# Rework of the modulation-vector computation in the preparation phase: one row product per section, then a spread through the identity

A Trainium2 kernel in raw Bass, reviewed for correctness before it was run.

## The reference

~~~python
import numpy as np
import jax
import jax.numpy as jnp
def _softmax(x, axis=-1):
    return jax.nn.softmax(x, axis=axis)
def _gelu(x):
    return jax.nn.gelu(x, approximate=True)
def _silu(x):
    return jax.nn.silu(x)
def _sigmoid(x):
    return jax.nn.sigmoid(x)
def _layernorm(x, axis=-1, eps=1e-05):
    m = jnp.mean(x, axis=axis, keepdims=True)
    v = jnp.var(x, axis=axis, keepdims=True)
    return (x - m) / jnp.sqrt(v + eps)
def _scatter_add(tgt, idx, src, axis=0):
    return tgt.at[idx].add(src)
def _segment_sum(src, seg, n):
    return jax.ops.segment_sum(src, seg, n)
kernel_name = 'mk_adaln_d2_jaxref_r4_15f364'
def setup_inputs(seed: int=0):
    np.random.seed(seed)
    _w = jnp.asarray
    def _L0_attn_setup():
        import jax, jax.numpy as jnp
        import numpy as np
        B, S, D_MODEL, D_STATE = (4, 512, 512, 64)
        C = 8.0
        SURPRISE_TEMP = 1.0
        RMS_EPS = 1e-06
        def _l2norm(x, eps=1e-12):
            n = jnp.sqrt(jnp.sum(x * x, axis=-1, keepdims=True))
            return x / jnp.maximum(n, eps)
        key = jax.random.key(seed)
        ks = jax.random.split(key, 9)
        std = 0.02
        return {'x': jax.random.normal(ks[0], (B, S, D_MODEL), dtype=jnp.float32), 'Wk': jax.random.normal(ks[1], (D_STATE, D_MODEL), dtype=jnp.float32) * std, 'Wv': jax.random.normal(ks[2], (D_STATE, D_MODEL), dtype=jnp.float32) * std, 'Wq': jax.random.normal(ks[3], (D_STATE, D_MODEL), dtype=jnp.float32) * std, 'Wa_w': jax.random.normal(ks[4], (D_STATE, D_MODEL), dtype=jnp.float32) * std, 'Wa_b': jnp.zeros((D_STATE,), dtype=jnp.float32), 'lam': jax.random.uniform(ks[5], (D_STATE,), dtype=jnp.float32, minval=4.0, maxval=9.0), 'norm_w': jnp.ones((D_STATE,), dtype=jnp.float32), 'Wo': jax.random.normal(ks[6], (D_MODEL, D_STATE), dtype=jnp.float32) * std}
    _L0_attn_in = _L0_attn_setup()
    def _L0_ffn_setup():
        import jax, jax.numpy as jnp
        import numpy as np
        GROUP_SIZE = 64
        def ternary_quant(w_fp32, g=GROUP_SIZE):
            w = w_fp32.astype(jnp.bfloat16)
            w_g = w.reshape(-1, g)
            scale = jnp.clip(jnp.mean(jnp.abs(w_g), axis=-1, keepdims=True), 1e-08, None)
            q = jnp.clip(jnp.round(w_g / scale), -1, 1)
            w_hat = (q * scale).reshape(w.shape)
            return w + jax.lax.stop_gradient(w_hat - w)
        def rms_norm(x):
            eps = jnp.finfo(x.dtype).eps.astype(jnp.float32)
            xf = x.astype(jnp.float32)
            inv = jax.lax.rsqrt(jnp.mean(xf * xf, axis=-1, keepdims=True) + eps)
            return (xf * inv).astype(x.dtype)
        key = jax.random.key(seed)
        k1, k2, k3 = jax.random.split(key, 3)
        B, S, D = (2, 512, 512)
        H = 4 * D
        x = jax.random.normal(k1, (B, S, D), dtype=jnp.float32).astype(jnp.bfloat16)
        w_gate_up = jax.random.normal(k2, (2 * H, D), dtype=jnp.float32) * 0.02
        w_proj = jax.random.normal(k3, (D, H), dtype=jnp.float32) * 0.02
        return {'x': x, 'w_gate_up': w_gate_up, 'w_proj': w_proj}
    _L0_ffn_in = _L0_ffn_setup()
    _L0_c = _w((lambda *s: np.random.randn(*s).astype(np.float32) * 0.05)(2, 512))
    _L0_wmod = _w((lambda *s: np.random.randn(*s).astype(np.float32) * 0.05)(512, 6 * 512) * 512 ** (-0.5))
    def _L1_attn_setup():
        import jax, jax.numpy as jnp
        import numpy as np
        NEG_INF = -1e+38
        def _wkv_scan(time_decay, time_first, key, value):
            B, S, D = key.shape
            w = -jnp.exp(time_decay)
            def step(carry, kv):
                num, den, mx = carry
                k, v = kv
                m_out = jnp.maximum(mx, k + time_first)
                e1 = jnp.exp(mx - m_out)
                e2 = jnp.exp(k + time_first - m_out)
                out = (e1 * num + e2 * v) / (e1 * den + e2)
                m_new = jnp.maximum(mx + w, k)
                e1 = jnp.exp(mx + w - m_new)
                e2 = jnp.exp(k - m_new)
                return ((e1 * num + e2 * v, e1 * den + e2, m_new), out)
            init = (jnp.zeros((B, D), jnp.float32), jnp.zeros((B, D), jnp.float32), jnp.full((B, D), NEG_INF, jnp.float32))
            kv = (jnp.moveaxis(key, 1, 0), jnp.moveaxis(value, 1, 0))
            _, out = jax.lax.scan(step, init, kv)
            return jnp.moveaxis(out, 0, 1)
        key = jax.random.key(seed)
        ks = jax.random.split(key, 10)
        B, S, H = (4, 512, 512)
        D = H
        return {'hidden': jax.random.normal(ks[0], (B, S, H), jnp.float32), 'time_decay': jax.random.normal(ks[1], (D,), jnp.float32), 'time_first': jax.random.normal(ks[2], (D,), jnp.float32), 'time_mix_key': jax.random.uniform(ks[3], (1, 1, H), jnp.float32), 'time_mix_value': jax.random.uniform(ks[4], (1, 1, H), jnp.float32), 'time_mix_receptance': jax.random.uniform(ks[5], (1, 1, H), jnp.float32), 'Wk': jax.random.normal(ks[6], (D, H), jnp.float32) / np.sqrt(H), 'Wv': jax.random.normal(ks[7], (D, H), jnp.float32) / np.sqrt(H), 'Wr': jax.random.normal(ks[8], (D, H), jnp.float32) / np.sqrt(H), 'Wo': jax.random.normal(ks[9], (H, D), jnp.float32) / np.sqrt(D)}
    _L1_attn_in = _L1_attn_setup()
    def _L1_ffn_setup():
        import jax, jax.numpy as jnp
        import numpy as np
        DIM = 512
        HID = 1408
        ZERO_POINT = 128.0
        def _qlinear(x, wq, scale):
            W = (wq.astype(jnp.float32) - ZERO_POINT) * scale[:, None]
            return jnp.einsum('bsd,hd->bsh', x, W)
        key = jax.random.key(seed)
        ks = jax.random.split(key, 7)
        B, S = (4, 512)
        sg = jax.random.uniform(ks[1], (HID,)) * (0.02 / np.sqrt(DIM)) + 0.0001
        su = jax.random.uniform(ks[3], (HID,)) * (0.02 / np.sqrt(DIM)) + 0.0001
        sd = jax.random.uniform(ks[5], (DIM,)) * (0.02 / np.sqrt(HID)) + 0.0001
        return {'x': jax.random.normal(ks[0], (B, S, DIM), dtype=jnp.float32), 'wq_gate': jax.random.randint(ks[2], (HID, DIM), 0, 64, dtype=jnp.int32), 's_gate': sg, 'wq_up': jax.random.randint(ks[4], (HID, DIM), 0, 64, dtype=jnp.int32), 's_up': su, 'wq_down': jax.random.randint(ks[6], (DIM, HID), 0, 64, dtype=jnp.int32), 's_down': sd}
    _L1_ffn_in = _L1_ffn_setup()
    _L1_c = _w((lambda *s: np.random.randn(*s).astype(np.float32) * 0.05)(2, 512))
    _L1_wmod = _w((lambda *s: np.random.randn(*s).astype(np.float32) * 0.05)(512, 6 * 512) * 512 ** (-0.5))
    _d = {'L0_attn_x': _L0_attn_in['x'], 'L0_attn_Wk': _L0_attn_in['Wk'], 'L0_attn_Wv': _L0_attn_in['Wv'], 'L0_attn_Wq': _L0_attn_in['Wq'], 'L0_attn_Wa_w': _L0_attn_in['Wa_w'], 'L0_attn_Wa_b': _L0_attn_in['Wa_b'], 'L0_attn_lam': _L0_attn_in['lam'], 'L0_attn_norm_w': _L0_attn_in['norm_w'], 'L0_attn_Wo': _L0_attn_in['Wo'], 'L0_ffn_w_gate_up': _L0_ffn_in['w_gate_up'], 'L0_ffn_w_proj': _L0_ffn_in['w_proj'], 'L0_c': _L0_c, 'L0_wmod': _L0_wmod, 'L1_attn_time_decay': _L1_attn_in['time_decay'], 'L1_attn_time_first': _L1_attn_in['time_first'], 'L1_attn_time_mix_key': _L1_attn_in['time_mix_key'], 'L1_attn_time_mix_value': _L1_attn_in['time_mix_value'], 'L1_attn_time_mix_receptance': _L1_attn_in['time_mix_receptance'], 'L1_attn_Wk': _L1_attn_in['Wk'], 'L1_attn_Wv': _L1_attn_in['Wv'], 'L1_attn_Wr': _L1_attn_in['Wr'], 'L1_attn_Wo': _L1_attn_in['Wo'], 'L1_ffn_wq_gate': _L1_ffn_in['wq_gate'], 'L1_ffn_s_gate': _L1_ffn_in['s_gate'], 'L1_ffn_wq_up': _L1_ffn_in['wq_up'], 'L1_ffn_s_up': _L1_ffn_in['s_up'], 'L1_ffn_wq_down': _L1_ffn_in['wq_down'], 'L1_ffn_s_down': _L1_ffn_in['s_down'], 'L1_c': _L1_c, 'L1_wmod': _L1_wmod}
    _x0 = _d['L0_attn_x']
    _d['L0_attn_x'] = jax.random.normal(jax.random.fold_in(jax.random.key(seed), 1), (2, 1024, 512), dtype=_x0.dtype)
    del _x0
    return _d
def reference(L0_attn_x, L0_attn_Wk, L0_attn_Wv, L0_attn_Wq, L0_attn_Wa_w, L0_attn_Wa_b, L0_attn_lam, L0_attn_norm_w, L0_attn_Wo, L0_ffn_w_gate_up, L0_ffn_w_proj, L0_c, L0_wmod, L1_attn_time_decay, L1_attn_time_first, L1_attn_time_mix_key, L1_attn_time_mix_value, L1_attn_time_mix_receptance, L1_attn_Wk, L1_attn_Wv, L1_attn_Wr, L1_attn_Wo, L1_ffn_wq_gate, L1_ffn_s_gate, L1_ffn_wq_up, L1_ffn_s_up, L1_ffn_wq_down, L1_ffn_s_down, L1_c, L1_wmod):
    def _L0_attn_ref(x, Wk, Wv, Wq, Wa_w, Wa_b, lam, norm_w, Wo):
        import jax, jax.numpy as jnp
        import numpy as np
        B, S, D_MODEL, D_STATE = (4, 512, 512, 64)
        C = 8.0
        SURPRISE_TEMP = 1.0
        RMS_EPS = 1e-06
        def _l2norm(x, eps=1e-12):
            n = jnp.sqrt(jnp.sum(x * x, axis=-1, keepdims=True))
            return x / jnp.maximum(n, eps)
        b, s, _ = x.shape
        d = Wk.shape[0]
        k = _l2norm(x @ Wk.T)
        v = x @ Wv.T
        q = _l2norm(x @ Wq.T)
        r = jax.nn.sigmoid(x @ Wa_w.T + Wa_b)
        log_a = jnp.log(jax.nn.sigmoid(lam) + 1e-08)
        alpha = jnp.exp(C * r * log_a)
        def step(H, inp):
            k_t, v_t, q_t, a_t = inp
            pred = jnp.einsum('bk,bkv->bv', q_t, H)
            err = jnp.sum((v_t - pred) ** 2, axis=-1, keepdims=True)
            surprise = jax.nn.sigmoid(err / (SURPRISE_TEMP + 1e-06))
            kH = jnp.einsum('bk,bkv->bv', k_t, H)
            delta = k_t[:, :, None] * (v_t - kH)[:, None, :]
            a = a_t[:, :, None]
            H = a * H + (1.0 - a) * (surprise[:, :, None] * delta)
            y_t = jnp.einsum('bk,bkv->bv', q_t, H)
            return (H, y_t)
        H0 = jnp.zeros((b, d, d), dtype=x.dtype)
        xs = (jnp.swapaxes(k, 0, 1), jnp.swapaxes(v, 0, 1), jnp.swapaxes(q, 0, 1), jnp.swapaxes(alpha, 0, 1))
        _, ys = jax.lax.scan(step, H0, xs)
        y = jnp.swapaxes(ys, 0, 1)
        yf = y.astype(jnp.float32)
        yn = yf * jax.lax.rsqrt(jnp.mean(yf * yf, axis=-1, keepdims=True) + RMS_EPS)
        yn = (yn * norm_w).astype(y.dtype)
        return yn @ Wo.T
    def _L0_ffn_ref(x, w_gate_up, w_proj):
        import jax, jax.numpy as jnp
        import numpy as np
        GROUP_SIZE = 64
        def ternary_quant(w_fp32, g=GROUP_SIZE):
            w = w_fp32.astype(jnp.bfloat16)
            w_g = w.reshape(-1, g)
            scale = jnp.clip(jnp.mean(jnp.abs(w_g), axis=-1, keepdims=True), 1e-08, None)
            q = jnp.clip(jnp.round(w_g / scale), -1, 1)
            w_hat = (q * scale).reshape(w.shape)
            return w + jax.lax.stop_gradient(w_hat - w)
        def rms_norm(x):
            eps = jnp.finfo(x.dtype).eps.astype(jnp.float32)
            xf = x.astype(jnp.float32)
            inv = jax.lax.rsqrt(jnp.mean(xf * xf, axis=-1, keepdims=True) + eps)
            return (xf * inv).astype(x.dtype)
        wq_gu = ternary_quant(w_gate_up)
        gu = jnp.einsum('bsd,hd->bsh', x, wq_gu)
        gate, up = jnp.split(gu, 2, axis=-1)
        h = jax.nn.silu(gate) * up
        hn = rms_norm(h)
        wq_p = ternary_quant(w_proj)
        return jnp.einsum('bsh,dh->bsd', hn, wq_p)
    def _L1_attn_ref(hidden, time_decay, time_first, time_mix_key, time_mix_value, time_mix_receptance, Wk, Wv, Wr, Wo):
        import jax, jax.numpy as jnp
        import numpy as np
        NEG_INF = -1e+38
        def _wkv_scan(time_decay, time_first, key, value):
            B, S, D = key.shape
            w = -jnp.exp(time_decay)
            def step(carry, kv):
                num, den, mx = carry
                k, v = kv
                m_out = jnp.maximum(mx, k + time_first)
                e1 = jnp.exp(mx - m_out)
                e2 = jnp.exp(k + time_first - m_out)
                out = (e1 * num + e2 * v) / (e1 * den + e2)
                m_new = jnp.maximum(mx + w, k)
                e1 = jnp.exp(mx + w - m_new)
                e2 = jnp.exp(k - m_new)
                return ((e1 * num + e2 * v, e1 * den + e2, m_new), out)
            init = (jnp.zeros((B, D), jnp.float32), jnp.zeros((B, D), jnp.float32), jnp.full((B, D), NEG_INF, jnp.float32))
            kv = (jnp.moveaxis(key, 1, 0), jnp.moveaxis(value, 1, 0))
            _, out = jax.lax.scan(step, init, kv)
            return jnp.moveaxis(out, 0, 1)
        shifted = jnp.pad(hidden, ((0, 0), (1, 0), (0, 0)))[:, :-1]
        xk = hidden * time_mix_key + shifted * (1.0 - time_mix_key)
        xv = hidden * time_mix_value + shifted * (1.0 - time_mix_value)
        xr = hidden * time_mix_receptance + shifted * (1.0 - time_mix_receptance)
        k = jnp.einsum('bsh,dh->bsd', xk, Wk)
        v = jnp.einsum('bsh,dh->bsd', xv, Wv)
        r = jax.nn.sigmoid(jnp.einsum('bsh,dh->bsd', xr, Wr))
        rwkv = _wkv_scan(time_decay, time_first, k, v)
        return jnp.einsum('bsd,hd->bsh', r * rwkv, Wo)
    def _L1_ffn_ref(x, wq_gate, s_gate, wq_up, s_up, wq_down, s_down):
        import jax, jax.numpy as jnp
        import numpy as np
        DIM = 512
        HID = 1408
        ZERO_POINT = 128.0
        def _qlinear(x, wq, scale):
            W = (wq.astype(jnp.float32) - ZERO_POINT) * scale[:, None]
            return jnp.einsum('bsd,hd->bsh', x, W)
        gate = _qlinear(x, wq_gate, s_gate)
        gate = jax.nn.silu(gate)
        up = _qlinear(x, wq_up, s_up)
        return _qlinear(gate * up, wq_down, s_down)
    x = L0_attn_x
    mod = (_silu(L0_c) @ L0_wmod).reshape(L0_c.shape[0], 6, 1, -1)
    sa, ca, ga, sb, cb, gb = (mod[:, 0], mod[:, 1], mod[:, 2], mod[:, 3], mod[:, 4], mod[:, 5])
    ga = (2 * (ga >= 0) - 1) * jnp.maximum(jnp.abs(ga), 0.25)
    gb = (2 * (gb >= 0) - 1) * jnp.maximum(jnp.abs(gb), 0.25)
    h = _layernorm(x, axis=-1) * (1 + ca) + sa
    x = x + ga * _L0_attn_ref(h, L0_attn_Wk, L0_attn_Wv, L0_attn_Wq, L0_attn_Wa_w, L0_attn_Wa_b, L0_attn_lam, L0_attn_norm_w, L0_attn_Wo)
    h = _layernorm(x, axis=-1) * (1 + cb) + sb
    x = x + gb * _L0_ffn_ref(h, L0_ffn_w_gate_up, L0_ffn_w_proj)
    mod = (_silu(L1_c) @ L1_wmod).reshape(L1_c.shape[0], 6, 1, -1)
    sa, ca, ga, sb, cb, gb = (mod[:, 0], mod[:, 1], mod[:, 2], mod[:, 3], mod[:, 4], mod[:, 5])
    ga = (2 * (ga >= 0) - 1) * jnp.maximum(jnp.abs(ga), 0.25)
    gb = (2 * (gb >= 0) - 1) * jnp.maximum(jnp.abs(gb), 0.25)
    h = _layernorm(x, axis=-1) * (1 + ca) + sa
    x = x + ga * _L1_attn_ref(h, L1_attn_time_decay, L1_attn_time_first, L1_attn_time_mix_key, L1_attn_time_mix_value, L1_attn_time_mix_receptance, L1_attn_Wk, L1_attn_Wv, L1_attn_Wr, L1_attn_Wo)
    h = _layernorm(x, axis=-1) * (1 + cb) + sb
    x = x + gb * _L1_ffn_ref(h, L1_ffn_wq_gate, L1_ffn_s_gate, L1_ffn_wq_up, L1_ffn_s_up, L1_ffn_wq_down, L1_ffn_s_down)
    return x
_drawn_inputs = setup_inputs
def setup_inputs(seed=0):
    import zlib
    import numpy as np
    out = dict(_drawn_inputs(seed))
    spreads = {'L0_attn_Wa_b': (0.0, 2.0), 'L0_attn_norm_w': (1.0, 0.6)}
    factors = {'L0_attn_Wa_w': 7.257,
     'L1_attn_time_first': 2.684,
     'L1_attn_time_mix_key': 3.815,
     'L1_attn_time_mix_receptance': 4.474,
     'L1_ffn_s_gate': 8.0,
     'L1_ffn_s_up': 8.0,
     'L1_ffn_s_down': 8.0}
    for name, (base, spread) in spreads.items():
        noise = np.random.default_rng([zlib.crc32(name.encode()), seed]).standard_normal(out[name].shape)
        drawn = base * np.exp(spread * noise) if base else spread * noise
        out[name] = jnp.asarray(drawn.astype(out[name].dtype))
    for name, factor in factors.items():
        out[name] = (out[name] * factor).astype(out[name].dtype)
    return out
~~~

## The kernel before

This version passed the check below.

Parts that the change does not touch are left out, as marked.

~~~python
from contextlib import ExitStack
import concourse.bass as bass
from concourse import mybir
F32 = mybir.dt.float32
BF16 = mybir.dt.bfloat16
F16 = mybir.dt.float16
I32 = mybir.dt.int32
ALU = mybir.AluOpType
ACT = mybir.ActivationFunctionType
AX = mybir.AxisListType
P = 128
B, S, D = 2, 1024, 512
KD = D // P
NS = 64
TG = 512
NJ = TG // P
NG = B * S // TG
GB = S // TG
NT = B * S // P
NC = S // P
H0 = 2048
H1 = 1408
M0, M1 = H0 // P, H1 // P
GROUP = 64
MID = P // 2 - 1
REFINE = 5
SETTLED = 4e-12
SPAN = 2.3e17
HS = 16.0
NSCALE = 64.0
EPS_LN, EPS_RMS0, EPS_F32 = 1e-5, 1e-6, 1.1920928955078125e-07
SURPRISE = 1.0 + 1e-6
NEG_INF = -1e38
class Count:
    def __init__(self, eng, sem, start=0):
        self.eng, self.sem, self.start, self.n = eng, sem, start, 0
    def did(self, ins):
        ins.then_inc(self.sem, 1)
        self.n += 1
    def settle(self):
        self.eng.wait_ge(self.sem, self.start + self.n)
    def link(self, ins):
        self.did(ins)
        self.settle()
def prime(eng, *sems):
    for s in sems:
        eng.sem_inc(s, 1)
def each_group_ahead(eng, body):
    with eng.Fori(0, NG - 2) as g:
        body(g, 2)
    body(NG - 2, 1)
    body(NG - 1, 0)
def each_group(eng, body, steps=NG):
    with eng.Fori(0, steps - 1) as g:
        body(g, True)
    body(steps - 1, False)
def prepare(nc, dram, keep, ctx):
    MS = 4
    def sb(name, shape, dt):
        return ctx.enter_context(nc.sbuf_tensor(name, shape, dt))
    def pb(name, shape, dt=F32):
        return ctx.enter_context(nc.psum_tensor(name, shape, dt))
    def sem(name):
        return ctx.enter_context(nc.semaphore(name))
    ident, ones, cum, half, mask = keep["ident"], keep["ones"], keep["cum"], keep["half"], keep["mask"]
    groupmean = keep["groupmean"]
    cT = sb("cT", [P, 2, KD, B], F32)
    csilu = sb("csilu", [P, 2, KD, B], F32)
    ctmp = sb("ctmp", [P, 2, KD, B], F32)
    cbc = sb("cbc", [P, 2, KD, B, P], F32)
    wmod = sb("wmod", [P, MS, KD, D], F32)
    gmag = sb("gmag", [P, D], F32)
    gsgn = sb("gsgn", [P, D], F32)
    sdown = sb("sdown", [P, D], F32)
    lam = sb("lam", [P, NS], F32)
    sgu = sb("sgu", [P, 2, M1], F32)
    decay = sb("decay", [P, KD], F32)
    ps = [pb(f"prep_ps{i}", [P, D]) for i in range(2)]
    params_in, c_in = sem("params_in"), sem("c_in")
    wmod_in = [sem(f"wmod_in{i}") for i in range(MS)]
    kept_in, rows_in = sem("kept_in"), sem("rows_in")
    consts, gmean_ready = sem("consts"), sem("gmean_ready")
    c_tanh, c_silu = sem("c_tanh"), sem("c_silu")
    mod_ps, mod_out = sem("mod_ps"), sem("mod_out")
    lam_exp, lam_sig, lam_ln = sem("lam_exp"), sem("lam_sig"), sem("lam_ln")
    dve_steps, decay_exp = sem("dve_steps"), sem("decay_exp")
    sections = [(la, j) for la in range(2) for j in range(6)]
    KIND = {0: 0, 1: 1, 3: 2, 4: 3}
    block = ctx.enter_context(nc.Block())
    @block.sync
    def _(sp):
        for la in range(2):
            sp.dma_start(cT[:, la], dram[f"c{la}"].rearrange("(k p) b -> p k b", p=P)).then_inc(c_in, 16)
        for n, (la, j) in enumerate(sections):
            if n >= MS:
                sp.wait_ge(mod_ps, (n - MS) + 1 + sum(jj in (2, 5) for _, jj in sections[:n - MS + 1]))
            sp.dma_start(wmod[:, n % MS], dram[f"wmod{la}"][:, j * D:(j + 1) * D]
                         .rearrange("(k p) n -> p k n", p=P)).then_inc(wmod_in[n % MS], 16)
        sp.dma_start(keep["w4"][:], dram["w4"].rearrange("(k p) n -> p k n", p=P)).then_inc(kept_in, 16)
        sp.dma_start(keep["wo0"][:], dram["wo0"]).then_inc(kept_in, 16)
        sp.wait_ge(kept_in, 32)
    @block.gpsimd
    def _(pool):
        params = [(lam[:], dram["lam"].partition_broadcast(P)), (keep["bab"][:], dram["wab"].partition_broadcast(P)),
                  (sdown[:], dram["sdown"].partition_broadcast(P)),
                  (keep["normw"][:], dram["normw"].rearrange("(p a) -> p a", a=1)),
                  (sgu[:, 0], dram["sgate"]),
                  (sgu[:, 1], dram["sup"]),
                  (decay[:], dram["decay"]),
                  (keep["first"][:], dram["first"]),
                  (keep["mix"][:], dram["mix"])]
        for dst, src in params:
            pool.dma_start(dst, src).then_inc(params_in, 16)
        nc.gpsimd.memset(ident[:], 0.0).then_inc(consts, 1)
        nc.gpsimd.memset(ones[:], 1.0).then_inc(consts, 1)
        nc.gpsimd.memset(groupmean[:], 1.0 / GROUP).then_inc(consts, 1)
        nc.gpsimd.memset(mask[:], 0.5).then_inc(consts, 1)
        pool.wait_ge(consts, 4)
        nc.gpsimd.affine_select(out=ident[:], in_=ident[:], compare_op=ALU.not_equal, fill=1.0, base=0,
                                pattern=[[-1, P]], channel_multiplier=1).then_inc(consts, 1)
        nc.gpsimd.affine_select(out=half[:, 0:1], in_=ones[:, 0:1], compare_op=ALU.is_ge, fill=0.0, base=MID,
                                pattern=[[0, 1]], channel_multiplier=-1).then_inc(consts, 1)
        nc.gpsimd.affine_select(out=half[:, 1:2], in_=ones[:, 0:1], compare_op=ALU.is_gt, fill=0.0, base=-MID,
                                pattern=[[0, 1]], channel_multiplier=1).then_inc(consts, 1)
        nc.gpsimd.affine_select(out=cum[:], in_=ones[:], compare_op=ALU.is_ge, fill=0.0, base=0,
                                pattern=[[1, P]], channel_multiplier=-1).then_inc(consts, 1)
        nc.gpsimd.affine_select(out=mask[:, 0:2], in_=mask[:, 0:2], compare_op=ALU.is_gt, fill=0.0, base=0,
                                pattern=[[0, 2], [1, P]], channel_multiplier=-1).then_inc(consts, 1)
        nc.gpsimd.affine_select(out=mask[:, 2], in_=mask[:, 2], compare_op=ALU.is_ge, fill=0.0, base=0,
                                pattern=[[1, P]], channel_multiplier=-1).then_inc(consts, 1)
        nc.gpsimd.affine_select(out=groupmean[:, 0:GROUP], in_=groupmean[:, 0:GROUP], compare_op=ALU.is_gt,
                                fill=0.0, base=GROUP, pattern=[[0, GROUP]], channel_multiplier=-1).then_inc(gmean_ready, 1)
        nc.gpsimd.affine_select(out=groupmean[:, GROUP:P], in_=groupmean[:, GROUP:P], compare_op=ALU.is_ge,
                                fill=0.0, base=-GROUP, pattern=[[0, GROUP]], channel_multiplier=1).then_inc(gmean_ready, 1)
    @block.scalar
    def _(act):
        act.wait_ge(c_in, 32)
        nc.scalar.activation(ctmp[:], cT[:], ACT.Tanh, scale=0.5).then_inc(c_tanh, 1)
        act.wait_ge(params_in, 16 * 9)
        nc.scalar.activation(lam[:], lam[:], ACT.Exp, scale=-1.0).then_inc(lam_exp, 1)
        nc.scalar.activation(decay[:], decay[:], ACT.Exp).then_inc(decay_exp, 1)
        act.wait_ge(lam_sig, 3)
        nc.scalar.activation(lam[:], lam[:], ACT.Ln).then_inc(lam_ln, 1)
        for g in range(2):
            act.dma_start(keep["x_first"][:, g], dram["x"][g * TG:(g + 1) * TG, :].rearrange("(j p) d -> p j d", p=P)
                          ).then_inc(rows_in, 16)
        act.wait_ge(rows_in, 32)
    @block.tensor
    def _(pe):
        pe.wait_ge(c_silu, 2)
        n_out = 0
        for n, (la, j) in enumerate(sections):
            pe.wait_ge(wmod_in[n % MS], 16 * (n // MS + 1))
            for b in ([None] if j in KIND else range(B)):
                if n_out >= 2:
                    pe.wait_ge(mod_out, n_out - 1)
                dst = ps[n_out % 2]
                if b is None:
                    for f in range(KD):
                        for k in range(KD):
                            mm = nc.tensor.matmul(dst[:, f * B:(f + 1) * B], wmod[:, n % MS, k, f * P:(f + 1) * P],
                                                  csilu[:, la, k, :], start=(k == 0), stop=(k == KD - 1))
                else:
                    for k in range(KD):
                        mm = nc.tensor.matmul(dst[:], cbc[:, la, k, b, :], wmod[:, n % MS, k, :],
                                              start=(k == 0), stop=(k == KD - 1))
                mm.then_inc(mod_ps, 1)
                n_out += 1
        pe.wait_ge(gmean_ready, 2)
    @block.vector
    def _(dve):
        c = Count(dve, dve_steps)
        dve.wait_ge(c_tanh, 1)
        dve.wait_ge(c_in, 32)
        c.link(nc.vector.scalar_tensor_tensor(ctmp[:], ctmp[:], 1.0, cT[:], ALU.add, ALU.mult))
        nc.vector.tensor_scalar(csilu[:], ctmp[:], 0.5, None, ALU.mult).then_inc(c_silu, 1)
        dve.wait_ge(c_silu, 1)
        nc.vector.tensor_copy(cbc[:].rearrange("p l k b n -> p (l k b) n"),
                              csilu[:].rearrange("p l k (b o) -> p (l k b) o", o=1).broadcast_to([P, 2 * KD * B, P])
                              ).then_inc(c_silu, 1)
        dve.wait_ge(lam_exp, 1)
        c.link(nc.vector.tensor_scalar(lam[:], lam[:], 1.0, None, ALU.add))
        nc.vector.reciprocal(lam[:], lam[:]).then_inc(lam_sig, 1)
        dve.wait_ge(lam_sig, 1)
        nc.vector.tensor_scalar(lam[:], lam[:], 1e-8, None, ALU.add).then_inc(lam_sig, 2)
        dve.wait_ge(lam_ln, 1)
        nc.vector.tensor_scalar(keep["loga4"][:], lam[:], 4.0, None, ALU.mult).then_inc(dve_steps, 1)
        c.n += 1
        dve.wait_ge(decay_exp, 1)
        c.did(nc.vector.tensor_scalar(keep["wdecay"][:], decay[:], -1.0, None, ALU.mult))
        dve.wait_ge(params_in, 16 * 9)
        dve.wait_ge(consts, 10)
        c.did(nc.vector.tensor_scalar(cum[:], cum[:], half[:, 0:1], None, ALU.subtract))
        c.did(nc.vector.tensor_scalar(keep["sgate1"][:], sgu[:, 0], 0.5 / HS, None, ALU.mult))
        c.did(nc.vector.scalar_tensor_tensor(keep["sgu1"][:], sgu[:, 0], 0.5 / HS / HS, sgu[:, 1], ALU.mult, ALU.mult))
        n_out = 0
        for n, (la, j) in enumerate(sections):
            for b in ([None] if j in KIND else range(B)):
                dve.wait_ge(mod_ps, n_out + 1)
                src = ps[n_out % 2]
                if b is None:
                    kind = KIND[j]
                    dst = keep["modv"][:, la * 4 + kind].rearrange("p f b -> p (f b)")
                    one, scale = (1.0 if kind in (1, 3) else 0.0), (HS if kind >= 2 else 1.0)
                    nc.vector.tensor_scalar(dst, src[:, 0:KD * B], one, scale, ALU.add, ALU.mult).then_inc(mod_out, 1)
                else:
                    c.link(nc.vector.tensor_scalar(gsgn[:], src[:], 0.0, 2.0, ALU.is_ge, ALU.mult))
                    c.link(nc.vector.scalar_tensor_tensor(gmag[:], gsgn[:], -1.0, src[:], ALU.add, ALU.mult))
                    c.link(nc.vector.tensor_scalar(gmag[:], gmag[:], 0.25, None, ALU.max))
                    gate = keep["gates"][:, 2 * la + (j == 5), b]
                    last = nc.vector.scalar_tensor_tensor(gate, gsgn[:], -1.0, gmag[:], ALU.add, ALU.mult)
                    c.link(last)
                    if (la, j) == (1, 5):
                        last = nc.vector.scalar_tensor_tensor(gate, gate, 1.0 / NSCALE, sdown[:], ALU.mult, ALU.mult)
                    else:
                        last = nc.vector.tensor_scalar(gate, gate, {(0, 2): 1.0, (0, 5): 1.0 / NSCALE, (1, 2): 0.5}[la, j],
                                                       None, ALU.mult)
                    last.then_inc(mod_out, 1)
                n_out += 1
def scan_inputs(nc, dram, keep, scan, ctx):
    def sb(name, shape, dt=F32):
        return ctx.enter_context(nc.sbuf_tensor(name, shape, dt))
    def pb(name, shape, dt=F32):
        return ctx.enter_context(nc.psum_tensor(name, shape, dt))
    def sem(name):
        return ctx.enter_context(nc.semaphore(name))
# ... lines 227 to 234 left out
    power = sb("power_in", [P, 2 * NJ])
    z, la = sb("gate_z", [P, NJ, NS]), sb("log_alpha", [P, NJ, NS])
    up, upin, down = (sb(n, [P, NJ, NS]) for n in ("up", "upin", "down"))
    lprev, be = upin, z
# ... lines 239 to 241 left out
    eh = scan["eh"]
    pt = [pb(f"in_t{i}", [P, TG]) for i in range(2)]
    pp = pb("in_proj", [P, NJ, 4 * NS])
    pc = pb("in_cum", [P, TG])[:, 0:NJ * NS].rearrange("p (j d) -> p j d", d=NS)
    pe_sum = pb("in_sum", [P, TG])[0:NS, 0:2 * NJ].rearrange("p (j k) -> p j k", k=2)
    pl = [pb(f"in_l{i}", [P, TG]) for i in range(2)]
    x_in, ln_steps, xn_ready = sem("x_in"), sem("ln_steps"), sem("xn_ready")
    t_full, h_ready, proj = sem("t_full"), sem("h_ready"), sem("proj")
# ... lines 250 to 257 left out
    LN, SHORT = 14, 5
    CODES = keep["wi"].shape[2]
    CUT = CODES // 3
# ... lines 261 to 278 left out
    def _(dve):
        prime(dve, tilde_ready, v_out, l_out)
        def norm_stats(c, x):
# ... lines 282 to 287 left out
            c.settle()
            nc.vector.tensor_scalar(var[:], mv[:, :, 1], EPS_LN, None, ALU.add).then_inc(var_ready, 1)
        def norm_rows(c, g, x):
            dve.wait_ge(rstd_ready, g + 1)
# ... lines 292 to 301 left out
        def group(g, ahead):
            c = Count(dve, ln_steps, g * LN + c0.n - (0 if ahead else LN - SHORT))
            def convert(i):
                nc.vector.tensor_scalar(keep["wi"][:, bass.ds(g, 1), i * CUT:(i + 1) * CUT].rearrange("p o n -> p (o n)"),
                                        codes[:, i * CUT:(i + 1) * CUT], 128.0, None, ALU.subtract).then_inc(codes_out, 1)
            dve.wait_ge(proj, g + 1 + 1)
            nc.vector.tensor_tensor(z[:], pp[:, :, 3 * NS:], keep["bab"][:].unsqueeze(1).broadcast_to([P, NJ, NS]),
                                    ALU.add).then_inc(z_ready, 1)
            nc.vector.tensor_copy(scan["v"][:, bass.ds(g * NJ, NJ)], pp[:, :, 2 * NS:3 * NS]).then_inc(v_out, 1)
            dve.wait_ge(sq_ready, g + 1)
            c.link(nc.vector.tensor_reduce(norm[:], sq[:], AX.X, ALU.add))
            nc.vector.tensor_scalar(norm[:], norm[:], 1e-24, None, ALU.max).then_inc(norm_ready, 1)
            dve.wait_ge(codes_in, g * 16 + 16)
            convert(0)
            dve.wait_ge(inorm_ready, g + 1)
            for j in range(2):
                c.did(nc.vector.tensor_tensor(scan["kq"][:, bass.ds(g * NJ, NJ), j], pp[:, :, j * NS:(j + 1) * NS],
                                              inorm[:, :, j:j + 1].broadcast_to([P, NJ, NS]), ALU.mult))
            dve.wait_ge(tanh_z, g + 1)
            nc.vector.scalar_tensor_tensor(la[:], z[:], 1.0, keep["loga4"][:].unsqueeze(1).broadcast_to([P, NJ, NS]),
                                           ALU.add, ALU.mult).then_inc(la_ready, 1)
            convert(1)
            dve.wait_ge(la_ready, g + 1)
            dve.wait_ge(cum_ready, g + 1)
            nc.vector.tensor_tensor(lprev[:], pc, la[:], ALU.subtract).then_inc(lp_ready, 1)
            dve.wait_ge(alpha_ready, g + 1)
            c.link(nc.vector.tensor_scalar(be[:], scan["al"][:, bass.ds(g * NJ, NJ)], -1.0, 1.0, ALU.mult, ALU.add))
# ... lines 329 to 372 left out
    def _(act):
# ... lines 374 to 383 left out
        def group(g, ahead):
# ... lines 385 to 389 left out
            act.wait_ge(la_ready, g + 1)
            nc.scalar.activation(scan["al"][:, bass.ds(g * NJ, NJ)], la[:], ACT.Exp).then_inc(alpha_ready, 1)
            if ahead:
                modulated(g + 1)
# ... lines 394 to 400 left out
            act.wait_ge(tilde_ready, g * 6 + 4 + 1)
            nc.scalar.activation(scan["bt"][:, bass.ds(g * NJ, NJ)], bt[:], ACT.Copy).then_inc(bt_kept, 1)
            for j in range(NJ):
                act.wait_ge(kt_full, g * NJ + j + 1)
                act.wait_ge(l_full, g * NJ + 1)
                nc.scalar.activation(scan["kqT"][:, bass.ds(g * NJ + j, 1)].rearrange("p o k t -> p (o k t)"),
                                     pt[j % 2][0:NS, 0:3 * P], ACT.Copy)
                nc.scalar.activation(btT[:, j], pt[j % 2][0:NS, 3 * P:], ACT.Copy).then_inc(kt_out, 1)
        each_group_ahead(act, group)
    def lmat(pe, g, j):
# ... lines 411 to 415 left out
        nc.tensor.matmul(pl[j % 2][:, 0:3 * P], btT[:, j],
                         scan["kqT"][:, bass.ds(g * NJ + j, 1)].rearrange("p o k t -> p (o k t)"),
                         start=True, stop=True).then_inc(l_full, 1)
    @block.tensor
    def _(pe):
        prime(pe, t_full, proj, l_full)
        def feature_major(g, before):
            pe.wait_ge(kt_out, before * NJ + 1)
            pe.wait_ge(xn_ready, g * NJ + NJ)
            for k in range(KD):
                if k >= 2:
                    pe.wait_ge(h_ready, g * KD + k - 1)
                for j in range(NJ):
                    t = nc.tensor.transpose(pt[k % 2][:, j * P:(j + 1) * P], xn[:, j, k * P:(k + 1) * P], keep["ident"][:])
                t.then_inc(t_full, 1)
        def projections(g):
            pe.wait_ge(h_ready, g * KD + KD)
            pe.wait_ge(v_out, g + 1)
            for j in range(NJ):
                for k in range(KD):
                    mm = nc.tensor.matmul(pp[:, j], hT[:, k, j * P:(j + 1) * P], keep["w4"][:, k, :],
                                          start=(k == 0), stop=(k == KD - 1))
            mm.then_inc(proj, 1)
        feature_major(0, 0)
        projections(0)
        def group(g, ahead):
# ... lines 442 to 444 left out
            pe.wait_ge(exps_ready, g + 1)
            nc.tensor.matmul(pc.rearrange("p j d -> p (j d)"), keep["cum"][:], la[:].rearrange("p j d -> p (j d)"),
                             start=True, stop=True)
            for j in range(NJ):
                mm = nc.tensor.matmul(pe_sum[:, j], la[:, j], keep["half"][:], start=True, stop=True)
            mm.then_inc(cum_ready, 1)
            if ahead:
                projections(g + 1)
            pe.wait_ge(tilde_ready, g * 6 + 4 + 1)
            for j in range(NJ):
                if j >= 2:
                    pe.wait_ge(kt_out, g * NJ + j - 1 + 1)
                dst = pt[j % 2][0:NS, :]
                nc.tensor.matmul(dst[:, 0:P], kt[:, j, 0], keep["ident"][:], start=True, stop=True)
                nc.tensor.transpose(dst[:, P:2 * P], kt[:, j, 1], keep["ident"][:])
                nc.tensor.transpose(dst[:, 2 * P:3 * P], qy[:, j], keep["ident"][:])
                nc.tensor.transpose(dst[:, 3 * P:], bt[:, j], keep["ident"][:]).then_inc(kt_full, 1)
                if j >= 1:
                    lmat(pe, g, j - 1)
            lmat(pe, g, NJ - 1)
        each_group_ahead(pe, group)
def surprise_scan(nc, dram, keep, scan, ctx):
    def sb(name, shape, dt=F32):
        return ctx.enter_context(nc.sbuf_tensor(name, shape, dt))
    def pb(name, shape, dt=F32):
        return ctx.enter_context(nc.psum_tensor(name, shape, dt))
    def sem(name):
        return ctx.enter_context(nc.semaphore(name))
    R = REFINE + 1
# ... lines 474 to 486 left out
    okrow = sb("okrow", [1, 4])
    pr = [pb(f"sc_r{b}", [P, TG])[:, 0:2 * NS].rearrange("p (k d) -> p k d", k=2) for b in range(B)]
    py = [pb(f"sc_y{b}", [P, TG])[:, 0:NS] for b in range(B)]
    ph = [pb(f"sc_h{b}", [P, TG])[0:NS, 0:NS] for b in range(B)]
    ready = sem("scan_ready")
    resid = [sem(f"resid{b}") for b in range(B)]
# ... lines 493 to 509 left out
    NPC = NC * R
# ... lines 511 to 515 left out
    def weights(q):
        return keep["wt"][:, bass.ds(q, 1)].rearrange("p o n -> p (o n)")
    pm = pb("mean_ps", [P, D])
    pf = pm[:, 0:P]
    wraw_in = [sem(f"wraw_in{i}") for i in range(2)]
    w_cast, mean_full, mean_taken, w_steps, w_scaled, w_pool, w_done = (
        sem(n) for n in ("w_cast", "mean_full", "mean_taken", "w_steps", "w_scaled", "w_pool", "w_done"))
    def piece(i, p, r):
        return i * (2 * R) + (p * R + r)
    block = ctx.enter_context(nc.Block())
    def tile(ap, n):
        return ap[:, bass.ds(n, 1)]
    @block.sync
    def _(sp):
        def load(n, p):
            for b in range(B):
                t = n + b * NC
                for dst, src in ((kqt[b], "kqT"), (lt[b], "LT"), (bts[b], "bt")):
                    sp.dma_start(dst[:, p:p + 1], tile(scan[src], t)).then_inc(loaded[b][p], 16)
        def load_piece(i, p, r):
            q = piece(i, p, r)
# ... lines 537 to 568 left out
    def _(dve):
# ... lines 570 to 580 left out
        c.settle()
        c.link(nc.vector.tensor_scalar(gh[:], g1[:], 0.5, None, ALU.mult))
        with dve.Fori(0, NC // 2) as i:
            for p in range(2):
                n = i * 2 + p
                for r in range(R):
                    for b in range(B):
                        t = n + b * NC
                        dve.wait_ge(resid[b], n * R + r + 1)
                        if r == 0:
                            nc.vector.tensor_tensor(base[b][:], tile(scan["v"], t).broadcast_to([P, 2, NS]), pr[b],
                                                    ALU.subtract).then_inc(res_out[b], 1)
                        else:
# ... lines 594 to 596 left out
                    dve.wait_ge(w_scaled, q + 1)
                    nc.vector.tensor_scalar(wscale, pm[:], 1e-8, None, ALU.max).then_inc(mean_taken, 1)
                    for b in range(B):
                        src = base[b] if r == 0 else res[b]
# ... lines 601 to 626 left out
        c.link(nc.vector.tensor_reduce(okp[:, 1:2], scan["span"][:], AX.X, ALU.max))
        c.link(nc.vector.tensor_scalar(okp[:, 2:3], okp[:, 1:2], SPAN, None, ALU.is_le))
        c.link(nc.vector.tensor_tensor(okp[:, 3:4], okp[:, 0:1], okp[:, 2:3], ALU.mult))
        dve.wait_ge(ok_t, 1)
# ... lines 631 to 633 left out
    def _(act):
        for b in range(B):
            prime(act, checked[b], y_out[b])
        def cast(q, r):
            nc.scalar.activation(wabs[:, r % 3], wraw[:, r % 2], ACT.Abs).then_inc(w_cast, 1)
            nc.scalar.activation(wsgn[:, r % 3], wraw[:, r % 2], ACT.Sign).then_inc(w_cast, 1)
            nc.scalar.activation(weights(q), wraw[:, r % 2], ACT.Copy).then_inc(w_cast, 1)
        act.wait_ge(wraw_in[0], 16)
        cast(0, 0)
        act.wait_ge(ready, 6)
        def chunks(i, more):
            for p in range(2):
                n = i * 2 + p
                for b in range(B):
                    t = n + b * NC
                    act.wait_ge(h_out[b], n + 1)
                    nc.scalar.activation(kept[b][:], state[b][:, p], ACT.Copy, scale=g1[:, bass.ds(t, 1)]
                                         ).then_inc(kept_ready[b], 1)
                for r in range(R):
# ... lines 653 to 664 left out
                for b in range(B):
# ... lines 666 to 671 left out
                    act.wait_ge(y_full[b], n + 2)
                    nc.scalar.activation(tile(keep["y"], t).rearrange("p o d -> p (o d)"), py[b], ACT.Copy
                                         ).then_inc(y_out[b], 1)
        each_group(act, chunks, NC // 2)
    @block.tensor
    def _(pe):
# ... lines 678 to 680 left out
        with pe.Fori(0, NC // 2) as i:
            for p in range(2):
                n = i * 2 + p
                for r in range(R):
                    for b in range(B):
# ... lines 686 to 693 left out
                        for kind in range(2):
                            if r == 0:
                                lhs, rhs = kqt[b][:, p, kind], state[b][:, p]
                            else:
                                lhs, rhs = lt[b][:, p, kind], w[b][:, (r - 1) % 2]
                            mm = nc.tensor.matmul(pr[b][:, kind], lhs, rhs, start=True, stop=True)
                        mm.then_inc(resid[b], 1)
                    q = piece(i, p, r)
                    pe.wait_ge(w_cast, q * 3 + 1)
                    pe.wait_ge(mean_taken, q + 1)
                    nc.tensor.matmul(pm[:], keep["groupmean"][:], wabs[:, r % 3], start=True, stop=True
                                     ).then_inc(mean_full, 1)
                for b in range(B):
# ... lines 707 to 709 left out
                    nc.tensor.matmul(ph[b], bts[b][:, p], wf,
                                     start=True, stop=True).then_inc(h_full[b], 1)
                for b in range(B):
                    t = n + b * NC
                    wf = w[b][:, REFINE % 2]
                    pe.wait_ge(y_out[b], n + 1)
                    nc.tensor.matmul(py[b], lt[b][:, p, 2], wf,
                                     start=True, stop=False)
                    nc.tensor.matmul(py[b], kqt[b][:, p, 2], state[b][:, p],
                                     start=False, stop=True).then_inc(y_full[b], 1)
        pe.wait_ge(ok_steps, 5)
        nc.tensor.transpose(pf[0:1, :], okp[:, 3:4], keep["ident"][:]).then_inc(ok_t, 1)
def general_scan(nc, keep, scan, ctx):
    def sb(name, shape, dt=F32):
        return ctx.enter_context(nc.sbuf_tensor(name, shape, dt))
    def pb(name):
        return ctx.enter_context(nc.psum_tensor(name, [P, TG], F32))
    def sem(name):
        return ctx.enter_context(nc.semaphore(name))
# ... lines 729 to 746 left out
    def _(dve):
        with dve.If(dve.value_load(keep["settled"][:]) == 0):
# ... lines 749 to 752 left out
            with dve.Fori(0, NT) as n:
# ... lines 754 to 759 left out
                nc.vector.tensor_scalar(beta[:], cols[:, 2], -0.5, 0.5, ALU.mult, ALU.add).then_inc(beta_ready, 1)
                nc.vector.tensor_scalar(h[:], h[:], first[:, bass.ds(n, 1)], None, ALU.mult).then_inc(h_ready, 1)
                dve.wait_ge(beta_ready, n * 2 + 1)
                nc.vector.tensor_tensor(beta[:], beta[:], cols[:, 0], ALU.mult).then_inc(beta_ready, 1)
# ... lines 764 to 796 left out
    def _(pe):
        with pe.If(pe.value_load(keep["settled"][:]) == 0):
            ident, ones = keep["ident"], keep["ones"]
            with pe.Fori(0, NT) as n:
                pe.wait_ge(rows_ready, n + 1)
                for i in range(4):
                    mm = nc.tensor.matmul(p_cols[0:NS, i * P:(i + 1) * P], rows[:, i], ident[:], start=True, stop=True)
                mm.then_inc(cols_full, 1)
                with pe.Fori(0, P) as t:
                    s = n * P + t
                    pe.wait_ge(cols_ready, n + 1)
                    pe.wait_ge(h_ready, s + n + 1)
                    nc.tensor.matmul(p_read[:, 0:2], h[:], cols[:, 0:2, bass.ds(t, 1)].rearrange("p k o -> p (k o)"),
                                     start=True, stop=True).then_inc(read_full, 1)
                    pe.wait_ge(e_ready, s + 1)
                    nc.tensor.matmul(p_err[:, 0:1], e[:, 1:2].broadcast_to([NS, P]), e[:, 1:2],
                                     start=True, stop=True).then_inc(err_full, 1)
                    pe.wait_ge(diag_ready, s + 1)
                    nc.tensor.matmul(p_spread[:, 0:P], ones[0:NS, :], diag[:], start=True, stop=True
# ... lines 816 to 819 left out
                pe.wait_ge(y_out, (n + 1) * P)
                nc.tensor.matmul(p_back[:, 0:NS], yT[:], ident[0:NS, 0:NS], start=True, stop=True).then_inc(back_full, 1)
def groups(nc, dram, keep, ctx):
    def sb(name, shape, dt=F32):
        return ctx.enter_context(nc.sbuf_tensor(name, shape, dt))
    def pb(name, shape, dt=F32):
        return ctx.enter_context(nc.psum_tensor(name, shape, dt))
    def sem(name):
        return ctx.enter_context(nc.semaphore(name))
# ... lines 829 to 881 left out
    ROOTS = 6
    T_LN = [1, 1 + KD, 1 + 2 * KD]
    O_F0, O_F1 = 0, 2
    G_F0, G_D0 = 0, M0
    G_W = G_D0 + NJ
# ... lines 887 to 890 left out
    HID = M0 + M1
# ... lines 892 to 917 left out
    def _(dve):
# ... lines 919 to 949 left out
        def first_steps(g, c, roots):
# ... lines 951 to 959 left out
            def attention(j):
# ... lines 961 to 964 left out
                t = tmp[:, 6 + j % 2]
                nc.vector.tensor_tensor(t, po[j % 2][:], row, ALU.mult).then_inc(a_free, 1)
                dve.wait_ge(a_free, g * NJ + j + 1)
                nc.vector.tensor_tensor(xnext[:, j], xnext[:, j], t, ALU.add).then_inc(next_done, 1)
# ... lines 969 to 976 left out
        def group(g, more):
# ... lines 978 to 980 left out
            def residual_shared(first, n, gate):
                for j in range(NJ):
                    dve.wait_ge(g_full, first + j + 2)
                    row = gates[:, gate, bass.ds(b, 1)].rearrange("p o d -> p (o d)")
                    nc.vector.tensor_tensor(tmp[:, 2 + j], pd[j], row, ALU.mult).then_inc(g_free, 1)
                for j in (1, 3):
                    dve.wait_ge(g_free, first + j + 2)
# ... lines 988 to 996 left out
            def residual(first, gate, scale):
                for j in range(NJ):
                    dve.wait_ge(g_full, first + j + 2)
                    row = gates[:, gate, bass.ds(b, 1)].rearrange("p o d -> p (o d)")
                    nc.vector.scalar_tensor_tensor(tmp[:, 2 + j], pd[j], scale[:, j:j + 1],
                                                   row, ALU.mult, ALU.mult).then_inc(g_free, 1)
                for j in range(NJ):
                    dve.wait_ge(g_free, first + j + 2)
# ... lines 1005 to 1175 left out
    def _(act):
        prime(act, t_free)
        def y_columns(g):
            act.wait_ge(t_full, g * NT5 + 1)
            nc.scalar.activation(ynT, pt[0][0:NS, :], ACT.Copy, scale=keep["normw"][:]).then_inc(t_free, 1)
        def modulated(g, i, layer, kind, split):
            b = g // GB
# ... lines 1183 to 1194 left out
        def group(g, more):
            def swiglu(layer, first_g, mt, between, behind=None):
                h0 = g * HID + (M0 if layer else 0)
                a0 = g * (HID - 2) + (M0 - 1 if layer else 0)
# ... lines 1199 to 1215 left out
                for m in range(mt):
                    act.wait_ge(hn_ready, h0 + m + 1)
                    nc.scalar.activation(hid16[:, m, 0], hn[:, m % 2], ACT.Copy).then_inc(hi_out, 1)
            def move_x(j):
                if j == 0:
                    act.wait_ge(out_done, g * 16 + 16)
                nc.scalar.activation(x[:, j], xnext[:, j], ACT.Copy).then_inc(x_moved, 1)
            swiglu(0, G_F0, M0, {M1 - NJ + j: lambda j=j: move_x(j) for j in range(NJ)})
            modulated(g, 1, 1, 0, False)
# ... lines 1225 to 1248 left out
    def _(pe):
# ... lines 1250 to 1265 left out
        def attention(g, js):
            pe.wait_ge(t_free, g * NT5 + 2)
            for j in js:
                if j >= 2:
                    pe.wait_ge(a_free, g * NJ + j - 1)
                nc.tensor.matmul(po[j % 2][:], ynT[:, j * P:(j + 1) * P], keep["wo0"][:],
                                 start=True, stop=True).then_inc(a_full, 1)
        def group(g, more):
            def swiglu(layer, first_g, first_o, mt, wgu, wd, acc, between, behind=None):
                h0 = g * HID + (M0 if layer else 0)
                for m in range(mt):
                    u = first_g + m
                    reuse(pe, g_free, g, NG5, u)
                    for i in range(2):
                        for s in range(2):
                            for k in range(KD):
# ... lines 1282 to 1286 left out
                                mm = nc.tensor.matmul(pg[u % 2][:, i], wgu[:, k, o:o + P], h16[:, s, k],
                                                      start=(s == 0 and k == 0), stop=(s == 1 and k == KD - 1))
                    mm.then_inc(g_full, 1)
                    if m in between:
                        between[m]()
# ... lines 1292 to 1294 left out
                for i, rows in enumerate((acc, sqh[:, (mt - 1) % 2])):
                    if i:
                        pe.wait_ge(sq_ready, h0 + mt)
                    for j in range(NJ):
                        mm = nc.tensor.matmul(po[u % 2][:, i * NJ + j:i * NJ + j + 1], rows[:, j * P:(j + 1) * P],
                                              ones[:, 0:1], start=True, stop=True)
                mm.then_inc(o_full, 1)
                if behind:
                    behind()
                u += 1
                pe.wait_ge(o_free, g * NO5 + u + 1)
                for j in range(NJ):
                    mm = nc.tensor.matmul(po[u % 2][:, j * P:(j + 1) * P], ones[:], diag[:, j], start=True, stop=True)
                mm.then_inc(o_full, 1)
                pe.wait_ge(g_free, g * NG5 + first_g + mt + 1)
                for m in range(mt):
                    pe.wait_ge(lo_out, h0 + m + 1)
                    for j in range(NJ):
# ... lines 1313 to 1315 left out
                        if m == mt - 1:
                            mm.then_inc(g_full, 1)
            swiglu(0, G_F0, O_F0, M0, keep["wgu"], keep["wproj"], accs[0], {})
            feature_major(g, 1)
            for m in range(KD):
# ... lines 1321 to 1323 left out
                for i in range(3):
# ... lines 1325 to 1334 left out
                    if i:
                        mm.then_inc(r_full if i == 2 else g_full, 1)
            pe.wait_ge(wo_in, g * 16 + 16)
            pe.wait_ge(g_free, g * NG5 + G_S8 + 1)
            for k in range(KD):
                pe.wait_ge(rw_ready, g * KD + k + 2)
                for j in range(NJ):
                    mm = nc.tensor.matmul(pd[j], rw[:, k, j * P:(j + 1) * P], wo[:, k, :],
                                          start=(k == 0), stop=(k == KD - 1))
                    if k == KD - 1:
                        mm.then_inc(g_full, 1)
            feature_major(g, 2)
            between, behind = {}, None
# ... lines 1348 to 1356 left out
STEPS = 83
_INS = ["x", "w4", "lam", "wab", "normw", "wo0", "wt", "c0", "wmod0", "decay", "first", "mix", "w1", "wo1",
        "codes", "sgate", "sup", "sdown", "c1", "wmod1"]
def build(nc, dram):
    with ExitStack() as whole:
        def sb(name, shape, dt=F32):
            return whole.enter_context(nc.sbuf_tensor(name, shape, dt))
# ... lines 1364 to 1381 left out
        with ExitStack() as early:
            def esb(name, shape, dt=F32):
                return early.enter_context(nc.sbuf_tensor(name, shape, dt))
# ... lines 1385 to 1399 left out
def kernel(**inputs):
# ... lines 1401 to 1430 left out
    for name in _INS:
        v = _np.ascontiguousarray(arrays[name])
        fed[f"in_{name}"] = v
        dram[name] = nc.dram_tensor(f"in_{name}", v.shape, _mybir.dt.from_np(v.dtype), kind="ExternalInput").ap()
    dram["out"] = nc.dram_tensor("out_0", (B * S, D), F32, kind="ExternalOutput").ap()
# ... lines 1436 to 1439 left out
~~~

## The change

Each of the twelve modulation sections is now computed once as a two-row product of silu(c) with the section's weights, `pm[n % 2][0:B, :]`. ScalarE copies that product into `mrow`. A second set of tiny matmuls against the identity turns the rows into feature-major columns or broadcasts one row to all 128 partitions. This removes the materialised broadcast `cbc` and many of the fp32 weight loads, and frees a `wmod` slot as soon as its row product is done. Products run one section ahead of spreads, so the copy is hidden.

~~~diff
--- before.py
+++ after.py
@@ -66,35 +66,38 @@
     groupmean = keep["groupmean"]
     cT = sb("cT", [P, 2, KD, B], F32)
     csilu = sb("csilu", [P, 2, KD, B], F32)
     ctmp = sb("ctmp", [P, 2, KD, B], F32)
-    cbc = sb("cbc", [P, 2, KD, B, P], F32)
+    mrow = sb("mrow", [B, 2, D], F32)
     wmod = sb("wmod", [P, MS, KD, D], F32)
     gmag = sb("gmag", [P, D], F32)
     gsgn = sb("gsgn", [P, D], F32)
     sdown = sb("sdown", [P, D], F32)
     lam = sb("lam", [P, NS], F32)
     sgu = sb("sgu", [P, 2, M1], F32)
     decay = sb("decay", [P, KD], F32)
     ps = [pb(f"prep_ps{i}", [P, D]) for i in range(2)]
+    pm = [pb(f"prep_row{i}", [P, D]) for i in range(2)]
     params_in, c_in = sem("params_in"), sem("c_in")
     wmod_in = [sem(f"wmod_in{i}") for i in range(MS)]
     kept_in, rows_in = sem("kept_in"), sem("rows_in")
     consts, gmean_ready = sem("consts"), sem("gmean_ready")
     c_tanh, c_silu = sem("c_tanh"), sem("c_silu")
-    mod_ps, mod_out = sem("mod_ps"), sem("mod_out")
+    row_ps, row_out, mod_ps, mod_out = sem("row_ps"), sem("row_out"), sem("mod_ps"), sem("mod_out")
     lam_exp, lam_sig, lam_ln = sem("lam_exp"), sem("lam_sig"), sem("lam_ln")
     dve_steps, decay_exp = sem("dve_steps"), sem("decay_exp")
     sections = [(la, j) for la in range(2) for j in range(6)]
     KIND = {0: 0, 1: 1, 3: 2, 4: 3}
+    def outs(n):
+        return sum(1 if j in KIND else B for _, j in sections[:n])
     block = ctx.enter_context(nc.Block())
     @block.sync
     def _(sp):
         for la in range(2):
             sp.dma_start(cT[:, la], dram[f"c{la}"].rearrange("(k p) b -> p k b", p=P)).then_inc(c_in, 16)
         for n, (la, j) in enumerate(sections):
             if n >= MS:
-                sp.wait_ge(mod_ps, (n - MS) + 1 + sum(jj in (2, 5) for _, jj in sections[:n - MS + 1]))
+                sp.wait_ge(row_ps, n - MS + 1)
             sp.dma_start(wmod[:, n % MS], dram[f"wmod{la}"][:, j * D:(j + 1) * D]
                          .rearrange("(k p) n -> p k n", p=P)).then_inc(wmod_in[n % MS], 16)
         sp.dma_start(keep["w4"][:], dram["w4"].rearrange("(k p) n -> p k n", p=P)).then_inc(kept_in, 16)
         sp.dma_start(keep["wo0"][:], dram["wo0"]).then_inc(kept_in, 16)
@@ -143,42 +146,54 @@
         nc.scalar.activation(lam[:], lam[:], ACT.Ln).then_inc(lam_ln, 1)
         for g in range(2):
             act.dma_start(keep["x_first"][:, g], dram["x"][g * TG:(g + 1) * TG, :].rearrange("(j p) d -> p j d", p=P)
                           ).then_inc(rows_in, 16)
+        for n in range(len(sections)):
+            act.wait_ge(row_ps, n + 1)
+            if n >= 2:
+                act.wait_ge(mod_ps, outs(n - 1))
+            nc.scalar.activation(mrow[:, n % 2], pm[n % 2][0:B, :], ACT.Copy).then_inc(row_out, 1)
         act.wait_ge(rows_in, 32)
     @block.tensor
     def _(pe):
-        pe.wait_ge(c_silu, 2)
-        n_out = 0
-        for n, (la, j) in enumerate(sections):
+        def products(n):
             pe.wait_ge(wmod_in[n % MS], 16 * (n // MS + 1))
-            for b in ([None] if j in KIND else range(B)):
-                if n_out >= 2:
-                    pe.wait_ge(mod_out, n_out - 1)
-                dst = ps[n_out % 2]
+            if n >= 2:
+                pe.wait_ge(row_out, n - 1)
+            for k in range(KD):
+                mm = nc.tensor.matmul(pm[n % 2][0:B, :], csilu[:, sections[n][0], k, :], wmod[:, n % MS, k, :],
+                                      start=(k == 0), stop=(k == KD - 1))
+            mm.then_inc(row_ps, 1)
+        def spread(n):
+            pe.wait_ge(row_out, n + 1)
+            row = mrow[:, n % 2]
+            for b in ([None] if sections[n][1] in KIND else range(B)):
+                out = outs(n) + (b or 0)
+                if out >= 2:
+                    pe.wait_ge(mod_out, out - 1)
+                dst = ps[out % 2]
                 if b is None:
                     for f in range(KD):
-                        for k in range(KD):
-                            mm = nc.tensor.matmul(dst[:, f * B:(f + 1) * B], wmod[:, n % MS, k, f * P:(f + 1) * P],
-                                                  csilu[:, la, k, :], start=(k == 0), stop=(k == KD - 1))
+                        mm = nc.tensor.matmul(dst[:, f * B:(f + 1) * B], row[:, f * P:(f + 1) * P], ident[0:B, 0:B],
+                                              start=True, stop=True)
                 else:
-                    for k in range(KD):
-                        mm = nc.tensor.matmul(dst[:], cbc[:, la, k, b, :], wmod[:, n % MS, k, :],
-                                              start=(k == 0), stop=(k == KD - 1))
+                    mm = nc.tensor.matmul(dst[:], ident[0:B, b:b + 1].broadcast_to([B, P]), row, start=True, stop=True)
                 mm.then_inc(mod_ps, 1)
-                n_out += 1
+        pe.wait_ge(c_silu, 1)
+        pe.wait_ge(consts, 10)
+        products(0)
+        for n in range(1, len(sections)):
+            products(n)
+            spread(n - 1)
+        spread(len(sections) - 1)
         pe.wait_ge(gmean_ready, 2)
     @block.vector
     def _(dve):
         c = Count(dve, dve_steps)
         dve.wait_ge(c_tanh, 1)
         dve.wait_ge(c_in, 32)
         c.link(nc.vector.scalar_tensor_tensor(ctmp[:], ctmp[:], 1.0, cT[:], ALU.add, ALU.mult))
         nc.vector.tensor_scalar(csilu[:], ctmp[:], 0.5, None, ALU.mult).then_inc(c_silu, 1)
-        dve.wait_ge(c_silu, 1)
-        nc.vector.tensor_copy(cbc[:].rearrange("p l k b n -> p (l k b) n"),
-                              csilu[:].rearrange("p l k (b o) -> p (l k b) o", o=1).broadcast_to([P, 2 * KD * B, P])
-                              ).then_inc(c_silu, 1)
         dve.wait_ge(lam_exp, 1)
         c.link(nc.vector.tensor_scalar(lam[:], lam[:], 1.0, None, ALU.add))
         nc.vector.reciprocal(lam[:], lam[:]).then_inc(lam_sig, 1)
         dve.wait_ge(lam_sig, 1)
~~~

## The check

The check is the build for the chip, then a run in the instruction-level simulator with its race detector on. The run must end, and the outputs must be finite and agree with the reference within bounds. The ways it can end:

A. it passes
B. a data race: two accesses to the same memory (SBUF, PSUM or DRAM) that nothing orders, a PSUM bank conflict among them
C. a semaphore race: a wait that different increments can meet, or an increment or clear that is not ordered with a wait and can change what the wait sees
D. deadlock or hang: instructions wait on each other for ever, whether the build finds the cycle, the simulator stops, or the run times out
E. NaN or inf turns up in an output or on the way
F. wrong values: finite, but they differ from the reference by more than the check allows
G. a read of memory that was never written or still holds another tile's data, or an access out of bounds
H. the build refuses the kernel: no space, an operand or instruction that the hardware rules do not allow, or a check of the builder such as low-precision accumulation
I. the chip stops the program with an error

## The review, before the run

The new chain is PE `products` → ACT copy → PE `spread` → DVE, with four double-buffered or ring-buffered resources.

**`wmod` slots (4).** Only `products` reads them now. Sync reloads slot n%4 after `sp.wait_ge(row_ps, n - MS + 1)`. `row_ps` gets one increment per section, on the last of four in-order matmuls, so n=4 waits for products(0). PE waits `16 * (n // MS + 1)` on that slot's own semaphore. Safe.

**`pm` banks (2).** ACT reads section n after `row_ps >= n + 1`. products(n+2) overwrites after `row_out >= n + 1`, the code's `n - 1` for its own n. For n=2 that is 1, so copy 0 is done. Each `pm` tensor is 128 x 512 fp32, exactly one bank, so ACT reading one never meets PE writing the other. The phase uses four banks in all.

**`mrow` slots (2).** ACT overwrites slot n%2 after `mod_ps >= outs(n - 1)`, the count of all outputs of sections 0 to n-2. At n=2 that is 1. At n=11, outs(10) = 8 + 5 = 13, and spread(9) issues output 12, which raises `mod_ps` to 13. PE reads after `row_out >= n + 1`. Safe both ways.

**`ps` banks.** `out = outs(n) + (b or 0)` reproduces the DVE's `n_out`, 16 in total. PE waits `mod_out >= out - 1`, so the consumer of out-2 has finished. In the gate path both reads of `src` are linked before the instruction that raises `mod_out`.

**Deadlock.**
- PE runs products(n) then spread(n-1). spread(n-1) needs copy n-1, which needs products(n-1) and spread(n-3), both earlier on PE.
- products(n) needs copy n-2, which spread(n-2) already required.
- ACT reaches its loop after `lam_sig >= 3`. The DVE gives that before its first wait on `mod_ps`, needing `lam_exp`, which ACT issued earlier. The `lam_ln` wait is met before ACT's loop.
- No cycle found.

**`ident`.** PE now reads it in this phase. `consts` counts four memsets plus six selects, exactly 10, and `pe.wait_ge(consts, 10)` needs all of them. The two `groupmean` selects use `gmean_ready`. DVE later rewrites `cum`, which PE does not read here.

**`c_silu`.** It now has one increment, and PE waits for 1. No reader of `cbc` remains. The removed copy did not use `Count`, so `dve_steps` arithmetic is unchanged.

**Shapes.**
- The product has K=128, M=2, N=512, and fits one bank.
- The column spread has lhsT [2,128] and rhs [2,2], giving out[p, b] = row[b, f*128+p]. This matches `modv`'s "p f b" order.
- The gate spread has lhsT[k, m] = ident[k, b], giving row[b] on every partition.
- All operands start at partition 0. A zero-step stationary operand already appears in `general_scan`: `e[:, 1:2].broadcast_to([NS, P])`.
- `ident`'s declaration is not shown, but it is already paired with scan tensors that default to fp32, such as `okp`.

**PSUM bits.** Four single-matmul groups share a bank in the column spread. The Trainium skill's PSUM page says a first matmul clears bits over the bank but not the data, and none of these groups accumulates later. The old code opened groups the same way.

**Uninitialised reads.** ACT reads only rows 0:B of `pm`, all 512 columns written. DVE reads 8 columns or the full bank, all written.

**Numerics.** The k accumulation has the same order as before. The identity adds one term times 1 and another times 0, so values and the gate signs survive.

**Space.** `cbc` frees 8 KiB per partition and `mrow` takes 4 KiB.

The place deserving least trust is ACT's `mod_ps` threshold guarding `mrow` reuse, since an index one lower would race. With real numbers it holds. What remains is a builder rule on the K=2 operands, or a clash with names in code not shown.

Chances: A 93%, B 2%, C 1%, D 1%, E 0.3%, F 1%, G 0.4%, H 1%, I 0.3%.
Forecast: A

## The result

The version passed the check.

## Which parts matter

Each of these was run through the same check:

- the change without its part at lines 147 to 147 (from `act.wait_ge(rows_in, 32)`) of the kernel before: deadlocked ("DeadlockException: Deadlock detected! / simulate(): machine quiescent with 33 timeline(s) still parked — deadlock: /   core 0 I-130: parked on DeviceAcquire { device: Engine { engine: PE, component: WAIT_STAGE }, role: OTHER, parts: DeviceParts { mask: 65535, mode: 0 } }")

## Why

The changed path is a chain: PE `products` → ACT copy → PE `spread` → DVE. The version passed, so its values, ordering and operands satisfied this check. The following lines carry that result.

**Row copy and its signal.** `spread(n)` starts with `pe.wait_ge(row_out, n + 1)`, and ACT raises `row_out` once per section. The one run with a part left out removed ACT's loop. Nothing else increments `row_out`.

In PE order come products(0), products(1), then spread(0), which would wait for `row_out` to reach 1. No copy remains to raise it, so PE never reaches products(2). DVE would then wait for its first `mod_ps`, and sync at n=6 would wait for `row_ps` to reach 3. The run did end in deadlock, with an instruction parked on PE's wait stage. The message does not name the semaphore, so that link comes from reading the code. The run shows that the loop is necessary; it does not test any threshold inside it. A threshold of `n` in spread would let PE read a row before its copy landed (not run).

**`mrow` reuse.** ACT waits for `mod_ps >= outs(n - 1)`, which covers every output of sections 0 to n-2. For n=4 that is outs(3) = 1 + 1 + 2 = 4, which includes both gate outputs of section 2, the previous user of the slot.

A second order holds as well. The PE loop issues spread(n-2) before products(n), and ACT has already waited for `row_ps >= n + 1`, raised by products(n). Matmuls finish in program order, by the Trainium skill's "TensorE: Matmul & The Clock Gate". The explicit wait therefore seems redundant here; a build without it alone was not run.

**`pm` reuse.** `pe.wait_ge(row_out, n - 1)` holds back products(n) until the copy of section n-2 is done. The preceding spread(n-2) already required the same count. The two `pm` and two `ps` tensors are each one bank, so ACT's read and PE's next write use different banks.

**`ps` reuse.** `out = outs(n) + (b or 0)` gives the same 0 to 15 numbering as the DVE's `n_out`. PE waits `mod_out >= out - 1`, so output out-2 has been consumed. Counting sections instead of outputs would drift after the first gate section, because that section makes two outputs (not run).

**`wmod` slots.** Only `products` reads them, and sync reloads after `sp.wait_ge(row_ps, n - MS + 1)`. Keeping the old output-based `mod_ps` formula would wait for that section's spread too, giving away some overlap (not run).

**`ident`.** PE now reads it early. `pe.wait_ge(consts, 10)` requires every one of the four memsets and six selects, so the identity is complete. Of the semaphores for the constants, the old PE code waited for `gmean_ready` alone, at its end. Without the new wait, nothing would order the identity's writes before the first two spreads (not run); later spreads wait for `mod_out`, which the DVE raises after its own `consts` wait.

**Counts after removing `cbc`.** `c_silu` now rises once, and the PE wait became 1. Leaving it at 2 would have stalled PE for ever (not run).

**Numbers.** The column spread yields out[p, b] = row[b, f*128+p], matching the `"p f b -> p (f b)"` view. The gate spread selects row b on all 128 partitions. The products accumulate over k in the previous order.

The evidence does not settle which individual waits are needed, nor how much error the identity product adds, only that the result stayed within bounds.

## On a chip

The pass does not show whether fp32 products against the identity, or a stationary operand with zero step such as `ident[0:B, b:b + 1].broadcast_to([B, P])`, behave exactly the same on silicon; nothing shown measures either. PSUM collisions, which the Trainium skill's "PSUM — Partial Sum Buffer" page describes as a hardware error, are kept away by the separate banks and the semaphore waits in the code, but no chip run confirms it.

## The review in hindsight

The forecast was right. The step that decided it was walking PE's order of products(n) and spread(n-1) against ACT's and DVE's waits, with the output counts worked out, such as outs(10) = 13.

There is one real flaw: the review named ACT's `mod_ps` threshold as the place of least trust and said "an index one lower would race". That was not checked against PE's loop. `products(n)` comes after `spread(n - 2)`, and ACT already waits `row_ps, n + 1` before the copy. With matmuls finishing in order, that wait alone covers the reuse, so the lower index looks harmless. The `row_out` wait in spread, the `mod_out` wait on `ps` and the new `consts` wait, each of which the review checked rightly, were better candidates for least trust, since no other line in the shown code fully stands in for them.

## What to carry to other kernels

When a stage is inserted between two engines, count its signal once per trip and find every line that raises it: the run without ACT's loop ended in deadlock. When one section yields several outputs, number the output buffers and their waits by outputs on both sides. Before calling a wait critical, check whether program order on the producing engine already implies it. Matmuls complete in issue order, but DMAs do not give that order, and an implied order is not by itself a reason to drop the wait.
